# A change to a kernel

A Trainium2 kernel in raw Bass. Each change is traced through the code before it is run; then its result is given, and at the end why.

## The inputs

The reference program's inputs, by name, type and shape:

~~~text
L0_attn_a_x: float32 [1, 1024, 256]
L0_attn_a_norm_w: float32 [256]
L0_attn_a_wq: float32 [2048, 256]
L0_attn_a_wk: float32 [2048, 256]
L0_attn_a_wv: float32 [2048, 256]
L0_attn_a_wo: float32 [256, 2048]
L0_attn_a_qA: float32 [16, 256]
L0_attn_a_qB: float32 [2048, 16]
L0_attn_a_kA: float32 [16, 256]
L0_attn_a_kB: float32 [2048, 16]
L0_attn_a_vA: float32 [16, 256]
L0_attn_a_vB: float32 [2048, 16]
L0_attn_a_oA: float32 [16, 2048]
L0_attn_a_oB: float32 [256, 16]
L0_attn_b_Wq: float32 [256, 2048]
L0_attn_b_Wk: float32 [256, 512]
L0_attn_b_Wv: float32 [256, 512]
L0_attn_b_Wo: float32 [2048, 256]
L0_ffn_gate_w: float32 [16, 256]
L0_ffn_w_gate: float32 [16, 176, 256]
L0_ffn_w_up: float32 [16, 176, 256]
L0_ffn_w_down: float32 [16, 256, 176]
L0_ffn_sw_gate: float32 [352, 256]
L0_ffn_sw_up: float32 [352, 256]
L0_ffn_sw_down: float32 [256, 352]
~~~

## The kernel

This version passes the check below. Parts that the changes do not touch are left out, as marked.

~~~python
from contextlib import ExitStack
import numpy as np
import concourse.bass as bass
from concourse import mybir
F32 = mybir.dt.float32
F32R = mybir.dt.float32r
BF16 = mybir.dt.bfloat16
U32 = mybir.dt.uint32
ALU = mybir.AluOpType
ACT = mybir.ActivationFunctionType
AX = mybir.AxisListType
P = 128
# ... lines 13 to 19 left out
HA = 16
# ... lines 21 to 26 left out
LB_ROWS = 64 + 3 * RANK
OA_ROWS = 96
LB_DONE, OB_DONE = HA, HA + 1
LORA_SCALE = 1.0 / RANK
NG = 8
QPG = 4
# ... lines 33 to 42 left out
LO_AT = XW
SLOT = XW + NC * GU + D
D0_LO_AT = LO_AT + D0_AT
NB = (T * TOPK + NE * (P - 1)) // P
NBP = 48
SHARED_CHUNKS = (128, 128, 96)
NSH = 2 * len(SHARED_CHUNKS)
NM = NSH + NB
SHW = 2 * NC * I_S + len(SHARED_CHUNKS) * D
# ... lines 52 to 58 stand in the diff
RAW_SLOT = (0, 1, 0, 1, 0, 1, 0) + (2, 3, 1, 0) * 2 + (2, 3, 1)
XG_RING = 8
YB_RING = 8
SCATTER_LAG = 2
TILE_ROWS = TOPK * P + TOPK
I32 = mybir.dt.int32
WO_RING = 4
OT_RING = 4
class Sems:
# ... lines 68 to 76 left out
def build(nc, d, out):
    ctx = ExitStack()
    with ctx:
        def sb(name, shape, dt=F32, c=ctx):
            return c.enter_context(nc.sbuf_tensor(name, shape, dt))
        sem = Sems(nc, ctx)
# ... lines 83 to 141 left out
        with own:
            la_s = sb("la_s", [LB_ROWS, NC, P], F32R, own)
            lb_hi = sb("lb_hi", [LB_ROWS, 2, 3 * P], F32R, own)
            lb_lo = sb("lb_lo", [LB_ROWS, 2, 3 * P], F32R, own)
# ... lines 146 to 301 left out
        def after(engine, name, n):
            if not isinstance(n, int) or n > 0:
# ... lines 304 to 323 left out
        def _(sp):
# ... lines 325 to 357 left out
            def ffn(s, before):
                def load(n):
                    r = RAW_SLOT[n]
                    if r in RAW_SLOT[:n]:
                        last = max(m for m in range(n) if RAW_SLOT[m] == r)
                        sp.wait_ge(sem(f"{s}_w_hi"), since(s, "w_hi") + high_parts(last))
                        if last < POOL_LO:
                            sp.wait_ge(sem(f"{s}_w_lo"), since(s, "w_lo") + 2 * (last + 1))
                        else:
                            sp.wait_ge(sem(f"{s}_w_lod"), since(s, "w_lod") + 2 * (last + 1 - POOL_LO))
                    elif r >= 2:
                        sp.wait_ge(sem(f"{s}_gu"), since(s, "gu") + 2 * NSH)
                        sp.wait_ge(sem(f"{s}_logits"), since(s, "logits") + 2)
# ... lines 371 to 395 left out
            sp.wait_ge(sem("f_down"), NSH + 39 + 1)
            sp.dma_start(wvb[:, :, :], d["wvb"]).then_inc(sem("b_wv_loaded"), 16)
            sp.dma_start(wsw[:, :, :], d["wsw"]).then_inc(sem("b_wv_loaded"), 16)
            sp.wait_ge(sem("f_w_lod"), 2 * (N_W - POOL_LO))
# ... lines 400 to 413 left out
            def stack(n, piece, r):
                pair, at = piece // 2 - 1, slice(HALF * (piece % 2), HALF * (piece % 2) + HALF)
                sp.wait_ge(sem("b_lo"), n + 1)
                for part, src, dst, which in ((qt_hi, 0, 0, 0), (qt_lo, 0, 64, 0), (qt_lo, 64, 0, 1), (qt_hi, 64, 64, 1)):
                    sp.dma_start(qh[dst:dst + 64, pair, which, at].bitcast(F32),
                                 part[src:src + 64, r, :].bitcast(F32)).then_inc(
                        sem(f"b_stacked{piece}"), 16)
            def group(g, gp):
                if not (isinstance(g, int) and g == NG - 1):
# ... lines 423 to 427 left out
                    if not (isinstance(g, int) and g >= NG - 2):
# ... lines 429 to 448 left out
        def _(dve):
# ... lines 450 to 457 left out
            def variance(s, half):
                me = sem(f"{s}_ln")
                for t in range(4 * half, 4 * half + 4):
                    dve.wait_ge(me, since(s, "ln") + 4 * half + t + 1)
                    v.bn_aggr(mv[:, t, :], stats[:, t, :]).then_inc(me, 1)
                dve.wait_ge(me, since(s, "ln") + 8 * half + 8)
                four = slice(4 * half, 4 * half + 4)
                ins = v.tensor_scalar(var[:, 0, four], mv[:, four, 1], LN_EPS, None, ALU.add)
                if s == "a":
                    ins.then_inc(sem("a_var_eps"), 1)
                    dve.wait_ge(sem("a_var_eps"), half + 1)
                    ins = v.scalar_tensor_tensor(out=var[:, 1, four], in0=var[:, 0, four], scalar=RMS_EPS,
                                                 in1=mv[:, four, 1], op0=ALU.mult, op1=ALU.add)
                ins.then_inc(sem(f"{s}_var"), 1)
            def normalized(s, half):
                dve.wait_ge(sem(f"{s}_rstd"), since(s, "rstd") + half + 1)
                for t in range(4 * half, 4 * half + 4):
                    v.tensor_scalar(z[:, t, :], x[:, t, :], mv[:, t, 0:1],
                                    rstd[:, 1 if s == "a" else 0, t:t + 1],
                                    ALU.subtract, ALU.mult).then_inc(sem(f"{s}_z"), 1)
# ... lines 478 to 488 left out
            def first_norm():
                for half in range(2):
# ... lines 491 to 493 left out
                    variance("a", half)
                normalized("a", 0)
                weff(0, 0, 4)
                normalized("a", 1)
            def norm_lo(s, half, bank):
                for q in range(2 * half, 2 * half + 2):
                    dve.wait_ge(sem(f"{s}_xt_hi"), since(s, "xt_hi") + q + 1)
                    at = slice(PAD + HALF * (q // 2), PAD + HALF * (q // 2) + HALF)
                    hi = xt_hi[:, q % 2, at].bitcast(F32)
                    if s == "a":
                        ins = v.scalar_tensor_tensor(out=xt_lo[:, q % 2, at], in0=ps[:, bank + q % 2, :],
                                                     scalar=norm_w[:, q % 2:q % 2 + 1], in1=hi,
                                                     op0=ALU.mult, op1=ALU.subtract)
                    else:
                        ins = v.tensor_tensor(xt_lo[:, q % 2, at], ps[:, bank + q % 2, :], hi, ALU.subtract)
                    ins.then_inc(sem(f"{s}_xt_lo"), 1)
            def residual(s, half):
                dve.wait_ge(sem(f"{s}_oacc"), HA * (half + 1))
                for n in range(2):
                    tiles = slice(4 * half + 2 * n, 4 * half + 2 * n + 2)
                    v.tensor_tensor(x[:, tiles, :], x[:, tiles, :],
                                    ps[:, ACC[s][half] + n, :].rearrange("p (t d) -> p t d", t=2),
                                    ALU.add).then_inc(sem(f"{s}_added"), 1)
            def mean_square(s, before, half):
                for t in range(4 * half, 4 * half + 4):
                    dve.wait_ge(sem(f"{before}_added"), t + 1 if before == "f" else t // 2 + 1)
                    v.bn_stats(stats[:, t, :], x[:, t, :]).then_inc(sem(f"{s}_ln"), 1)
# ... lines 521 to 538 left out
            norm_lo("a", 0, 0)
            norm_lo("a", 1, 2)
            def rope_a(h, piece):
                dve.wait_ge(sem("a_qk"), 4 * h + piece + 1)
                after(dve, "a_rot", 4 * h + piece - 1)
# ... lines 544 to 556 left out
            def row_inv(h, n):
                dve.wait_ge(sem("a_exp"), 4 * h + n + 1)
                after(dve, "a_pn", 4 * h + n - 3)
                v.reciprocal(rinv[:, 2 * n:2 * n + 2], rsum[:, 2 * n:2 * n + 2]).then_inc(sem("a_inv"), 1)
            def head_a(i, ip, u):
                for kind, dh, n in steps_a(("weff", "rope", "max", "inv"), i, u):
                    h = 2 * i + u + dh
                    if kind == "weff":
                        if isinstance(h, int) and h < 2:
# ... lines 566 to 575 left out
                if isinstance(i, int) and 0 <= 2 * i + u < 4:
# ... lines 577 to 602 left out
            def picked(s, half):
                four = slice(4 * half, 4 * half + 4)
                picks = slice(4 * half * TOPK, (4 * half + 4) * TOPK)
                dve.wait_ge(sem(f"{s}_logits"), since(s, "logits") + half + 1)
# ... lines 607 to 623 left out
            def out_proj(s, nxt):
# ... lines 625 to 632 left out
                for h in range(HA):
# ... lines 634 to 636 left out
                    elif h == 3:
                        mean_square(nxt, s, 0)
                    elif h == 4:
                        variance(nxt, 0)
                    elif h == 7:
                        normalized(nxt, 0)
# ... lines 643 to 646 left out
                    elif h == 10:
                        norm_lo(nxt, 0, 0)
# ... lines 649 to 651 left out
            def ffn(s, before):
# ... lines 653 to 707 left out
                def w_lo(n, part):
                    w, r = slot(s, n), raw_tile(n)
                    if part == 0:
                        dve.wait_ge(sem(f"{s}_w_hi"), since(s, "w_hi") + high_parts(n) - 1)
                        v.tensor_tensor(w[:, LO_AT:D0_LO_AT], r[:, 0:D0_AT], w[:, 0:D0_AT].bitcast(F32),
                                        ALU.subtract).then_inc(sem(f"{s}_w_lod"), 1)
                    else:
                        dve.wait_ge(sem(f"{s}_w_hi"), since(s, "w_hi") + high_parts(n))
                        v.tensor_tensor(w[:, D0_LO_AT:SLOT], r[:, D0_AT:D1_AT], w[:, D0_AT:D1_AT].bitcast(F32),
                                        ALU.subtract)
                        v.tensor_tensor(w[64:112, D1_AT:XW], r[64:112, D1_AT:XW], w[64:112, D1_AT:XW].bitcast(F32),
                                        ALU.subtract).then_inc(sem(f"{s}_w_lod"), 1)
                def turned_bank(b):
                    return ACC[before][1] if b % 2 else 3
                def x_lo(b):
                    dve.wait_ge(sem(f"{s}_xh"), since(s, "xh") + b + 1)
                    v.tensor_tensor(gx_lo[:, b % 2, :, :].rearrange("p c t -> p (c t)"), ps[:, turned_bank(b), 0:D],
                                    gx_hi[:, b % 2, :, :].rearrange("p c t -> p (c t)").bitcast(F32),
                                    ALU.subtract).then_inc(sem(f"{s}_xl"), 1)
                def shared_mul(k):
                    dve.wait_ge(sem(f"{s}_silu"), since(s, "silu") + k + 1)
                    dve.wait_ge(sem(f"{s}_gu"), since(s, "gu") + 2 * k + 2)
                    if k >= 2:
                        dve.wait_ge(sem(f"{s}_h_hi"), since(s, "h_hi") + k - 1)
                    rows = SHARED_CHUNKS[k % 3]
                    v.tensor_tensor(sh_h[s][0:rows, k % 2, :], ps[0:rows, (2 * k + 1) % 3, :], sh_sg[s][0:rows, k % 2, :],
                                    ALU.mult).then_inc(sem(f"{s}_h"), 1)
                def shared_lo(k):
                    dve.wait_ge(sem(f"{s}_h_hi"), since(s, "h_hi") + k + 1)
                    rows = SHARED_CHUNKS[k % 3]
                    v.tensor_tensor(sh_lo[s][0:rows, k % 2, :], sh_h[s][0:rows, k % 2, :],
                                    sh_hi[s][0:rows, k % 2, :].bitcast(F32), ALU.subtract).then_inc(sem(f"{s}_h_lo"), 1)
                def shared_add(half):
                    dve.wait_ge(sem(f"{s}_down"), since(s, "down") + 3 * half + 3)
                    for n in range(2):
                        tiles = slice(4 * half + 2 * n, 4 * half + 2 * n + 2)
                        v.tensor_tensor(x[:, tiles, :], x[:, tiles, :],
                                        ps[:, ACC[before][half] + n, :].rearrange("p (t d) -> p t d", t=2),
                                        ALU.add).then_inc(sem(f"{s}_shx"), 1)
                def mul(m):
                    dve.wait_ge(sem(f"{s}_silu"), since(s, "silu") + m + 1)
                    if m >= NSH + 2:
                        dve.wait_ge(sem(f"{s}_ht"), since(s, "ht") + m - NSH - 1)
                    u = m % 2
                    v.tensor_tensor(hb[:, u, 0:I_E], ps[:, u, I_E:GU], sg[:, u, :], ALU.mult)
                    v.tensor_tensor(hb[:, u, P + 64:P + 64 + I_E - P], ps[:, u, I_E + P:GU], sg[:, u, P:I_E],
                                    ALU.mult).then_inc(sem(f"{s}_h"), 1)
                def h_lo(m):
                    dve.wait_ge(sem(f"{s}_h_hi"), since(s, "h_hi") + m + 1)
                    v.tensor_tensor(ht_lo[:, m % 2, :, :].rearrange("p c t -> p (c t)"), ps[:, 2, 0:2 * P],
                                    ht_hi[:, m % 2, :, :].rearrange("p c t -> p (c t)").bitcast(F32),
                                    ALU.subtract).then_inc(sem(f"{s}_h_lo"), 1)
                def step(j):
                    if j + 2 < NM:
                        x_lo(j + 2 - NSH)
                    if j + 1 < NM:
                        mul(j + 1)
                    h_lo(j)
                    for n, part in DVE_LO.get(j, ()):
                        w_lo(n, part)
                v.memset(hb[:, :, I_E:P + 64], 0.0)
                v.memset(hb[:, :, I_E + 64:2 * P], 0.0)
                residual(before, 1)
                mean_square(s, before, 1)
                variance(s, 1)
                shared_mul(0)
                normalized(s, 1)
                shared_lo(0)
                shared_mul(1)
                norm_lo(s, 1, ACC[before][1])
# ... lines 778 to 802 stand in the diff
                        dve.wait_ge(sem("b_wv_hi"), 1)
                        v.tensor_tensor(wvb_lo[:, :, :], wvb[:, :, :], wvb_hi[:, :, :].bitcast(F32),
                                        ALU.subtract).then_inc(sem("b_wv_lo"), 1)
                    elif s == "f" and j == NM - 1:
                        dve.wait_ge(sem("b_wv_hi"), 2)
                        v.tensor_tensor(wsw_lo, wsw[:, :, :], wsw_hi.bitcast(F32),
                                        ALU.subtract).then_inc(sem("b_wv_lo"), 1)
                dve.wait_ge(sem(f"{s}_ex"), since(s, "ex") + 1)
                link(v.tensor_reduce(csum[:, :], ex[:, :, :], AX.X, ALU.add))
# ... lines 812 to 815 left out
                for t0 in range(0, NT, 2):
                    for k in range(TOPK):
                        for t in (t0, t0 + 1):
                            if k == 0:
                                dve.wait_ge(sem(f"{s}_{BACK[t0 // 2]}"), F_TOTAL[BACK[t0 // 2]] * (1 + (s == "g")))
                            else:
                                dve.wait_ge(sem(f"{s}_mixed"), since(s, "mixed") + made - (k < TOPK - 1 or t == t0))
                            ins = v.scalar_tensor_tensor(out=x[:, t, :], in0=yg[:, t, D * k:D * k + D],
                                                         scalar=cw[:, t, k:k + 1],
# ... lines 825 to 838 stand in the diff
            def cos_b(n, piece, r=None, bank=7):
                dve.wait_ge(sem("b_raw"), n + 1 - TURNED_BY_PE)
                after(dve, "b_lo", n - 1)
                half = piece % 2
                v.tensor_tensor(ra[:, half if r is None else r, :], ps[:, bank, :], rope[:, 0, HALF * half:HALF * half + HALF],
                                ALU.mult).then_inc(sem("b_cos"), 1)
            def low_b(n, kp, piece, r=None):
                dve.wait_ge(sem("b_hi"), n + 1)
# ... lines 847 to 880 left out
            def head(g, gp, hh):
                for kind, dh, i in steps(("max", "inv", "pt_lo", "o_add", "cos", "low"), g, hh):
# ... lines 883 to 892 left out
                    elif kind == "cos":
                        if isinstance(piece, int) and piece == 6:
# ... lines 895 to 922 left out
            normalized("b", 1)
            first_parts(1)
            first_low(0)
            norm_lo("b", 1, ACC["f"][0])
# ... lines 927 to 941 left out
        def _(pool):
# ... lines 943 to 952 left out
            def w_lo(h, u):
                pool.wait_ge(sem("a_w_hi"), h + 1)
                g_.tensor_tensor(wqk_lo[:, u, :, :, :], wef[:, u, :, 0:2, :], wqk_hi[:, u, :, :, :].bitcast(F32),
                                 ALU.subtract)
                g_.tensor_tensor(wv_lo[:, :, u, :], wef[:, u, :, 2, :], wv_hi[:, :, u, :].bitcast(F32),
                                 ALU.subtract).then_inc(sem("a_w_lo"), 1)
            def la_low():
                pool.wait_ge(sem("a_lr_hi"), 1)
                pool.wait_ge(sem("a_w_lo"), 1)
                rows = slice(64, LB_ROWS)
                g_.tensor_tensor(la_s[rows, :, :], la[rows, :, :], la_s[rows, :, :].bitcast(F32),
                                 ALU.subtract).then_inc(sem("a_lr_lo"), 1)
            def lb_low(h, u):
                pool.wait_ge(sem("a_lr_hi"), h)
                if isinstance(h, int) and h == 2:
                    pool.wait_ge(sem("a_lr_lo"), 1)
                g_.tensor_tensor(lb_lo[:, u, :], lb[:, u, :], lb_hi[:, u, :].bitcast(F32),
# ... lines 970 to 977 stand in the diff
            def oa_low(h):
                pool.wait_ge(sem("a_lr_hi"), OB_DONE + h)
                if h == 0:
                    pool.wait_ge(sem("a_lr_lo"), OB_DONE - 1)
                elif h == 3:
                    pool.wait_ge(sem("a_pn"), 4 * HA)
                    pool.wait_ge(sem("a_rot"), 4 * HA)
                rows = slice(32, 64)
                g_.tensor_tensor(oa_s[rows, h % WO_RING, :], oa[rows, h % WO_RING, :],
                                 oa_s[rows, h % WO_RING, :].bitcast(F32),
                                 ALU.subtract).then_inc(sem("a_lr_lo"), 1)
            def rot(h, u, piece):
                pool.wait_ge(sem("a_mul"), 4 * h + piece + 1)
                if piece == 0:
                    after(pool, "a_scores", 4 * h - 4)
                at = HALF * (piece % 2)
                dst = qr[:, u, at:at + HALF] if piece < 2 else kr[:, u, PAD + at:PAD + at + HALF]
                g_.tensor_tensor(dst, ra[:, piece % 2, :], rb[:, piece % 2, :], ALU.add).then_inc(sem("a_rot"), 1)
            def p_norm(h, n):
                pool.wait_ge(sem("a_inv"), 4 * h + n + 1)
                two = slice(2 * n, 2 * n + 2)
                g_.tensor_tensor(pa[:, two, 0:KW], pa[:, two, 0:KW],
# ... lines 1000 to 1014 stand in the diff
                    elif kind == "w_lo":
                        w_lo(h, (u + dh) % 2)
                    elif kind == "rotate":
                        rot(h, (u + dh) % 2, n)
                    elif kind == "norm":
                        p_norm(h, n)
            all_pairs(pool, head_a)
            for h in range(3, HA):
                oa_low(h)
            pool.wait_ge(sem("a_lr_lo"), OB_DONE + HA - 1)
            def ffn(s):
                def w_lo(n):
                    pool.wait_ge(sem(f"{s}_w_hi"), since(s, "w_hi") + n + 1)
                    if n >= 1:
                        pool.wait_ge(sem(f"{s}_w_lo"), since(s, "w_lo") + 2 * n)
                    if n < N_SH:
                        at = slice(SH_PART * n, SH_PART * n + SH_PART)
                        g_.tensor_tensor(w_sh[:, 1, at], raw_w[:, n, 0:SH_PART], w_sh[:, 0, at].bitcast(F32),
                                         ALU.subtract).then_inc(sem(f"{s}_w_lo"), 2)
                        return
                    w, r = slot(s, n), raw_tile(n)
                    g_.tensor_tensor(w[:, LO_AT:SLOT], r[:, 0:D1_AT], w[:, 0:D1_AT].bitcast(F32),
                                     ALU.subtract).then_inc(sem(f"{s}_w_lo"), 1)
                    pool.wait_ge(sem(f"{s}_w_lo"), since(s, "w_lo") + 2 * n + 1)
                    g_.tensor_tensor(w[64:112, D1_AT:XW], r[64:112, D1_AT:XW], w[64:112, D1_AT:XW].bitcast(F32),
                                     ALU.subtract).then_inc(sem(f"{s}_w_lo"), 1)
# ... lines 1041 to 1055 left out
                for n in range(OUT_SPLITS):
                    w_lo(n)
                pool.wait_ge(sem(f"{s}_w_lo"), since(s, "w_lo") + 2 * OUT_SPLITS)
                norm(s, 1)
                for n in range(OUT_SPLITS, POOL_LO):
                    w_lo(n)
                pool.wait_ge(sem(f"{s}_w_lo"), since(s, "w_lo") + 2 * POOL_LO)
# ... lines 1063 to 1079 left out
            def rot_b(n, piece, r=None):
# ... lines 1081 to 1083 left out
                pool.wait_ge(sem(f"b_swapped{r}"),
                             64 * (n // 2 + 1) - before if isinstance(n, int) else 32 * n + 64 - 32 * half - before)
# ... lines 1086 to 1099 left out
            def head(g, gp, hh):
                for kind, dh, i in steps(("norm", "rotate"), g, hh):
# ... lines 1102 to 1105 left out
                    if hh == QPG - 1 and kind == "norm" and not (isinstance(g, int) and not -1 <= g < NG - 1):
                        if i == V_SPLIT_AT:
                            v_lo_b(g + 1, 1 - gp)
                        if i == W_LO_AT and not (isinstance(g, int) and g >= NG - 2):
# ... lines 1110 to 1130 left out
        def _(act):
# ... lines 1132 to 1148 left out
            def lb_high(h, u):
                act.wait_ge(sem(f"wa_loaded{u}"), loads(h, u, 32))
                after(act, "a_lora", h - 1)
                s_.copy(lb_hi[:, u, :], lb[:, u, :]).then_inc(sem("a_lr_hi"), 1)
            def ob_high():
                act.wait_ge(sem("a_consts"), 48)
                s_.copy(ob_s[:, :], ob[:, :]).then_inc(sem("a_lr_hi"), 1)
            def oa_high(h):
                act.wait_ge(sem(f"a_wo_loaded{h % WO_RING}"), 32 * (h // WO_RING + 1))
                after(act, "a_ol", h - WO_RING + 1)
                s_.copy(oa_s[:, h % WO_RING, :], oa[:, h % WO_RING, :]).then_inc(sem("a_lr_hi"), 1)
# ... lines 1160 to 1192 left out
            def out_weight_hi(s, h):
                if s == "a":
                    act.wait_ge(sem("a_woe"), h + 1)
                    s_.copy(wos_a[:, h, 0, :], woe[:, h % 2, :]).then_inc(sem("a_wo_hi"), 1)
                else:
                    act.wait_ge(sem(f"b_wo_loaded{h % WO_RING}"), 16 * (h // WO_RING + 1))
                    s_.copy(wos_b[:, h, 0, :], wo_b[:, h % WO_RING, :]).then_inc(sem("b_wo_hi"), 1)
            def head_a(i, ip, u):
                if isinstance(i, int) and 2 * i + u == HA:
# ... lines 1202 to 1218 stand in the diff
                    elif kind == "exp":
                        exps(h, (u + dh) % 2, n)
                    elif kind == "pt":
                        pt_out(h, n)
                    elif kind == "o_out":
                        o_out(h, (u + dh) % 2, n)
            all_pairs(act, head_a)
            def out_proj(s, nxt):
                if s == "b":
                    out_hi(s, 0, 0)
                    out_hi(s, 0, 1)
                for h in range(HA):
# ... lines 1231 to 1234 left out
                    if s == "a" and h + 3 < HA:
                        oa_high(h + 3)
                out_hi(s, 1, 0)
                out_hi(s, 1, 1)
                for h in range(HA):
# ... lines 1240 to 1247 left out
                    if h in OUT_SPLIT_AT:
                        expert_hi(nxt, OUT_SPLIT_AT.index(h))
            def expert_hi(s, n, part=0):
                r = RAW_SLOT[n]
                act.wait_ge(sem(f"{s}_raw{r}"), since(s, f"raw{r}") + 16 * (RAW_SLOT[:n].count(r) + 1))
                if N_SH <= n < OUT_SPLITS:
                    act.wait_ge(sem("a_ot_lo" if s == "f" else "b_ot_lo"), HA + (4 * (n - N_SH + 1) if s == "f" else 0))
                elif n >= N_SH:
                    if slot_of(s, n) in HOT_SLOTS:
                        act.wait_ge(sem(f"{s}_rank"), since(s, "rank") + 2)
                    if slot_of(s, n) in (0, 1) + SH_SLOTS[s]:
                        act.wait_ge(sem(f"{s}_down"), since(s, "down") + NSH)
                if n < N_SH:
                    s_.copy(w_sh[:, 0, SH_PART * n:SH_PART * n + SH_PART], raw_w[:, n, 0:SH_PART]).then_inc(sem(f"{s}_w_hi"), 1)
                elif n < POOL_LO:
                    s_.copy(slot(s, n)[:, 0:XW], raw_tile(n)).then_inc(sem(f"{s}_w_hi"), 1)
                else:
                    at = slice(D0_AT, XW) if part else slice(0, D0_AT)
                    s_.copy(slot(s, n)[:, at], raw_tile(n)[:, at]).then_inc(sem(f"{s}_w_hi"), 1)
# ... lines 1267 to 1276 left out
            def ffn(s, before):
                def turned_bank(b):
                    return ACC[before][1] if b % 2 else 3
                def x_hi(b):
                    act.wait_ge(sem(f"{s}_tx"), since(s, "tx") + b + 1)
                    if b >= 2:
                        act.wait_ge(sem(f"{s}_gu"), since(s, "gu") + 2 * NSH + b - 1)
                    s_.copy(gx_hi[:, b % 2, :, :].rearrange("p c t -> p (c t)"),
                            ps[:, turned_bank(b), 0:D]).then_inc(sem(f"{s}_xh"), 1)
                def shared_silu(k):
                    act.wait_ge(sem(f"{s}_gu"), since(s, "gu") + 2 * k + 1)
                    if k >= 2:
                        act.wait_ge(sem(f"{s}_h"), since(s, "h") + k - 1)
                    rows = SHARED_CHUNKS[k % 3]
                    s_.activation(sh_sg[s][0:rows, k % 2, :], ps[0:rows, 2 * k % 3, :], ACT.Silu).then_inc(sem(f"{s}_silu"), 1)
                def shared_hi(k):
# ... lines 1293 to 1296 left out
                    s_.copy(sh_hi[s][0:rows, k % 2, :], sh_h[s][0:rows, k % 2, :]).then_inc(sem(f"{s}_h_hi"), 1)
                def silu(m):
                    act.wait_ge(sem(f"{s}_gu"), since(s, "gu") + NSH + m + 1)
                    s_.activation(sg[:, m % 2, :], ps[:, m % 2, 0:I_E], ACT.Silu).then_inc(sem(f"{s}_silu"), 1)
                def h_hi(m):
                    act.wait_ge(sem(f"{s}_ht"), since(s, "ht") + m - NSH + 1)
                    if m >= NSH + 2:
                        act.wait_ge(sem(f"{s}_down"), since(s, "down") + m - 1)
                    s_.copy(ht_hi[:, m % 2, :, :].rearrange("p c t -> p (c t)"), ps[:, 2, 0:2 * P]).then_inc(
                        sem(f"{s}_h_hi"), 1)
                def y_out(b):
                    act.wait_ge(sem(f"{s}_down"), since(s, "down") + NSH + b + 1)
                    u = b % YB_RING
                    if b >= YB_RING:
                        act.wait_ge(sem(f"{s}_sca{u}"), since(s, f"sca{u}") + 16 * (b // YB_RING))
                    s_.copy(yb[:, u, :], ps[:, ACC[before][0] + b % 2, 0:D]).then_inc(sem(f"{s}_ye"), 1)
                shared_silu(0)
                shared_hi(0)
                shared_silu(1)
                norm(s, 1, ACC[before][1])
                keep_z(s, 1)
                shared_hi(1)
                expert_hi(s, 5)
# ... lines 1320 to 1334 stand in the diff
                    if j + 2 < NM:
                        x_hi(j + 2 - NSH)
                    if j + 1 < NM:
                        silu(j + 1)
                    h_hi(j)
                    if j > NSH:
                        y_out(j - 1 - NSH)
                    for n, part in ACT_HI.get(j, ()):
                        expert_hi(s, n, part)
# ... lines 1344 to 1356 left out
            def raw_b(n, g, piece, bank=7):
# ... lines 1358 to 1360 left out
                if earlier >= 2 and not (isinstance(n, int) and n < 6):
# ... lines 1362 to 1376 left out
            def v_hi_b(g, gp):
                if isinstance(g, int) and g == 0:
# ... lines 1379 to 1401 left out
            def head(g, gp, hh):
                for kind, dh, i in steps(("exp", "pt_hi", "o_low", "raw", "high"), g, hh):
# ... lines 1404 to 1411 left out
                    elif kind == "raw":
                        raw_b(piece, g + 1 + dh, i)
                        if i == 5 and not (isinstance(g, int) and g + 1 + dh >= NG - 1):
# ... lines 1415 to 1417 left out
                    if hh == QPG - 1 and not (isinstance(g, int) and not -1 <= g < NG - 1):
                        if (kind, i) == ("exp", V_SPLIT_AT - 1):
                            v_hi_b(g + 1, 1 - gp)
                    if isinstance(g, int) and (g, hh, kind) == (-1, QPG - 1, "exp") and i < 2:
# ... lines 1422 to 1441 left out
            norm("b", 0, ACC["f"][1])
            first_high(0)
            norm("b", 1, ACC["f"][0])
# ... lines 1445 to 1462 left out
        def _(pe):
# ... lines 1464 to 1479 left out
            def xt(part, c, a, n):
                return (xt_hi, xt_lo)[part][:, c, PAD + a:PAD + a + n]
# ... lines 1482 to 1491 left out
            def lora(h, i, u):
                pe.wait_ge(sem("a_lr_lo"), h)
# ... lines 1494 to 1496 left out
                for c in range(NC):
                    mm(ps[:, c, 0:3 * P], la_s[:, c, :], lb_hi[:, u, :], True, False)
                    last = mm(ps[:, c, 0:3 * P], la_s[:, c, :], lb_lo[:, u, :], False, True)
                last.then_inc(sem("a_lora"), 1)
            def qk(h, u, piece):
# ... lines 1502 to 1505 left out
                elif isinstance(h, int) and h == 0:
                    pe.wait_ge(sem("a_xt_lo"), 2 * piece + 2)
                elif not (isinstance(h, int) and h == HA - 1):
# ... lines 1509 to 1529 left out
            def scores_a(h, u, n):
                if n == 0:
                    pe.wait_ge(sem("a_rot"), 4 * h + 4)
# ... lines 1533 to 1542 left out
            def turn_a(h, n):
                pe.wait_ge(sem("a_pn"), 4 * h + n + 1)
                after(pe, "a_pt", 4 * h + n - 1)
                if isinstance(h, int) and h == 0 and n == 0:
# ... lines 1547 to 1561 left out
            def low_rank_a(h):
                pe.wait_ge(sem("a_lr_lo"), OB_DONE + h)
                after(pe, "a_woe", h - 1)
                mm(ps[:, h % 2, 0:D], oa_s[:, h % WO_RING, :], ob_s[:, :]).then_inc(sem("a_ol"), 1)
            def head_a(i, ip, u):
                if isinstance(i, int) and 2 * i + u == HA - 1:
# ... lines 1568 to 1571 left out
                for kind, dh, n in steps_a(("lora", "qk", "values", "scores", "turn", "products"), i, u):
                    h = 2 * i + u + dh
                    if kind == "lora":
                        if not (isinstance(h, int) and h < 2):
# ... lines 1576 to 1587 left out
            def logits(s, half):
                pe.wait_ge(sem(f"{s}_xt_lo"), since(s, "xt_lo") + 2 * half + 2)
                if half == 0:
                    pe.wait_ge(sem(f"{s}_wg_lo"), since(s, "wg_lo") + 1)
                for t in range(4 * half, 4 * half + 4):
                    last = three(ps[:, 3, NE * t:NE * t + NE], lambda c, a: xt(a, c, P * t, P),
                                 lambda c, b: (wg_hi, wg_lo)[b][:, c, :])
                last.then_inc(sem(f"{s}_logits"), 1)
            def out_proj(s, nxt):
                def step(half, h):
# ... lines 1598 to 1601 left out
                    for m in range(4):
                        o = ps[:, ACC[s][half] + m // 2, D * (m % 2):D * (m % 2) + D]
# ... lines 1604 to 1612 left out
                for h in range(HA):
# ... lines 1614 to 1618 left out
                    elif h == 11:
                        logits(nxt, 0)
            out_proj("a", "f")
            def ffn(s, before):
                def ranks():
                    pe.wait_ge(sem(f"{s}_kc"), since(s, "kc") + 32)
                    pe.wait_ge(sem(f"{s}_chosen"), since(s, "chosen") + 2)
                    every = chosen[:, :, :].rearrange("p t e -> p (t e)")
                    t_.matmul(ps[:, 3, 128:256], upper, every, start=True, stop=False, skip_group_check=True)
                    for t in range(NT - 1):
                        rest = NT - 1 - t
                        t_.matmul(ps[:, 3, 128 + NE * (t + 1):256].rearrange("p (t e) -> p t e", e=NE), ones,
                                  chosen[:, t, :].unsqueeze(1).broadcast_to([P, rest, NE]),
                                  start=False, stop=t == NT - 2, skip_group_check=True)
                    for t in range(NT):
                        last = t_.matmul(ps[:, 3, 256:272], ones, chosen[:, t, :], start=t == 0, stop=t == NT - 1,
                                         skip_group_check=True)
                    last.then_inc(sem(f"{s}_rank"), 1)
# ... lines 1637 to 1650 left out
                def weights(n, part):
                    if part == 0:
                        pe.wait_ge(sem(f"{s}_w_lo"), since(s, "w_lo") + 2 * min(n + 1, POOL_LO))
                    if n >= POOL_LO:
                        pe.wait_ge(sem(f"{s}_w_lod"), since(s, "w_lod") + 2 * (n - POOL_LO) + part + 1)
                def shared_gate_up(k):
                    half, c = divmod(k, 3)
                    rows = SHARED_CHUNKS[c]
                    if k == 0:
                        pe.wait_ge(sem(f"{s}_w_lo"), since(s, "w_lo") + 2 * N_SH)
# ... lines 1661 to 1667 left out
                    if k >= 1:
                        pe.wait_ge(sem(f"{s}_silu"), since(s, "silu") + k)
                    product((2 * k + 1) % 3, I_S).then_inc(sem(f"{s}_gu"), 1)
                def shared_down(k):
                    half, c = divmod(k, 3)
                    rows = SHARED_CHUNKS[c]
                    pe.wait_ge(sem(f"{s}_h_lo"), since(s, "h_lo") + k + 1)
                    for m in range(4):
                        o = ps[:, ACC[before][half] + m // 2, D * (m % 2):D * (m % 2) + D]
                        for n, (a, w) in enumerate(((0, 0), (0, 1), (1, 0))):
                            ins = t_.matmul(o, (sh_hi, sh_lo)[a][s][0:rows, k % 2, P * m:P * m + P],
                                            w_sh[0:rows, w, SH_DOWN + D * c:SH_DOWN + D * c + D],
                                            start=c == 0 and n == 0 and m % 2 == 0, stop=c == 2 and n == 2,
                                            skip_group_check=True)
                    ins.then_inc(sem(f"{s}_down"), 1)
                def operand(m, at, n):
                    return w_ex[:, bass.ds(offset[m] + at, n)]
                def turned_bank(b):
                    return ACC[before][1] if b % 2 else 3
# ... lines 1687 to 1696 left out
                def gate_up(m):
                    b = m - NSH
                    weights(N_SH + min(b, NE - 1), 0)
                    pe.wait_ge(sem(f"{s}_xl"), since(s, "xl") + b + 1)
                    pe.wait_ge(sem(f"{s}_h"), since(s, "h") + m - 1)
                    three(ps[:, m % 2, 0:GU], lambda c, a: (gx_hi, gx_lo)[a][:, b % 2, c, :],
                          lambda c, b: operand(m, LO_AT * b + GU * c, GU)).then_inc(sem(f"{s}_gu"), 1)
                def find_expert(m):
                    b = m - NSH
# ... lines 1706 to 1708 left out
                def turn_h(m):
                    pe.wait_ge(sem(f"{s}_h"), since(s, "h") + m + 1)
                    pe.wait_ge(sem(f"{s}_h_lo"), since(s, "h_lo") + m)
# ... lines 1712 to 1714 left out
                def down(m):
                    pe.wait_ge(sem(f"{s}_h_lo"), since(s, "h_lo") + m + 1)
                    b = m - NSH
                    weights(N_SH + min(b, NE - 1), 1)
                    o = ps[:, ACC[before][0] + b % 2, 0:D]
                    if b < 2:
                        pe.wait_ge(sem(f"{s}_shx"), since(s, "shx") + 2)
                    else:
                        pe.wait_ge(sem(f"{s}_ye"), since(s, "ye") + b - 1)
                    u = m % 2
                    mm(o, ht_hi[:, u, 0, :], operand(m, D0_AT, D), True, False)
                    mm(o, ht_hi[:, u, 0, :], operand(m, D0_LO_AT, D), False, False)
                    mm(o, ht_lo[:, u, 0, :], operand(m, D0_AT, D), False, False)
                    mm(o, ht_hi[:, u, 1, :], operand(m, D1_AT, D), False, False)
                    mm(o, ht_lo[:, u, 1, :], operand(m, D1_AT, D), False, True).then_inc(sem(f"{s}_down"), 1)
                shared_gate_up(0)
# ... lines 1731 to 1754 stand in the diff
                    if j + 1 < NM:
                        gate_up(j + 1)
                    if j + 2 < NM:
                        find_expert(j + 2)
                    turn_h(j)
                    if j > NSH:
                        down(j - 1)
                down(NM - 1)
                if s == "f":
                    pe.wait_ge(sem("f_added"), 4)
                    keep_warm(16)
                    norm("b", 0, ACC["f"][1])
# ... lines 1767 to 1816 left out
            def turn(h, par, s):
                after(pe, "b_pt_lo", CHB * h + s - 1)
                if isinstance(h, int) and h == 0 and s == 0:
# ... lines 1820 to 1848 left out
            def head(g, gp, hh):
                for kind, dh, i in steps(("scores", "turn", "products", "proj"), g, hh):
                    h = QPG * g + hh + dh
                    if kind == "scores":
                        scores(h, *head_at(g, gp, hh, dh), i)
                        if isinstance(g, int) and (g, hh) == (-1, QPG - 1) and i in (1, 2):
# ... lines 1855 to 1870 left out
            norm("b", 1, ACC["f"][0])
# ... lines 1872 to 1904 left out
def steps(kinds, g, hh):
    found = []
    for kind in kinds:
        piece = kind in PIECES
        for n, due in enumerate(DUE[kind]):
            if piece:
                behind, at = divmod(due - 10000 * hh, 10000 * QPG)
                if at >= 10000:
                    continue
                exists = not isinstance(g, int) or 0 <= g + behind * -1 < NG - 1
            else:
                behind, at = divmod(due, 10000)
                exists = not isinstance(g, int) or 0 <= QPG * g + hh - behind < QPG * NG
            if exists:
                found.append((at, kind, -behind, n))
    return [step[1:] for step in sorted(found)]
DUE_A = {
# ... lines 1922 to 1932 left out
    "o_out": [6909, 10401],
    "lora": [-23336],
    "weff": [-26505],
    "lb_hi": [-38200],
    "lb_lo": [-31600],
    "w_hi": [-22148],
    "w_lo": [-20996],
    "values": [-5947, -5197, -5193, -4867, -4660],
# ... lines 1941 to 1946 stand in the diff
        for n, due in enumerate(DUE_A[kind]):
            if kind in PAIRED:
                behind, at = divmod(due - 10000 * u, 20000)
                if at >= 10000:
                    continue
# ... lines 1952 to 1958 stand in the diff
def head_at(g, gp, hh, dh):
    dg, hh = divmod(hh + dh, QPG)
    return g + dg, (gp + dg) % 2, hh
def pieces_before(g, hh):
    done = sum(due < 10000 * hh + DUE["products"][8] for due in DUE["proj"])
    return 6 * g + 6 + (0 if isinstance(g, int) and g == NG - 1 else done)
def heads_before(hh, piece):
    return hh + (DUE["proj"][piece] % 10000 - DUE["products"][11]) // 10000 + 1
# ... lines 1967 to 1969 left out
V_SPLIT_AT, W_LO_AT = 3, 6
OT_ALL = {"a": 2 * HA, "b": 2 * QPG * NG}
OT_READY = {"a": 2, "b": 4}
ACC = {"a": (6, 4), "f": (6, 4), "b": (4, 6), "g": (4, 6)}
CB_SIZE = 2848 + 2 * P
CF_SIZE = 282 + NBP
OUT_SPLIT_AT = (3, 5, 10, 12, 15)
OUT_SPLITS = len(OUT_SPLIT_AT)
# ... lines 1978 to 1984 stand in the diff
    return n + 1 + max(0, n + 1 - POOL_LO)
FIRST_PIECES = (0, 2, 1, 3, 4, 5)
FIRST_BANKS = (0, 2, 0, 2, 6, 7)
VALUE_BANKS = (4, 5, 4, 5, 4, 5, 4, 5)
TURNED_BY_PE = 4
def uses(u, ring):
    return len(range(u, NB, ring))
BACK = ("raw0", "raw1", "consts", "kc")
F_TOTAL = {"ln": 2 * NT, "var": 2, "rstd": 2, "z": NT, "zt": 4, "xt_hi": 4, "xt_lo": 4,
           "consts": 48, "kc": 48, "wg_hi": 1, "wg_lo": 1, "logits": 2, "chosen": 2, "rank": 2, "hot": 2,
           "idx": 4, "route": 34, "ex": 1, "raw0": 16 * RAW_SLOT.count(0) + 16, "raw1": 16 * RAW_SLOT.count(1) + 16,
           "raw2": 16 * RAW_SLOT.count(2), "raw3": 16 * RAW_SLOT.count(3),
           "w_hi": 2 * N_W - POOL_LO, "w_lo": 2 * POOL_LO, "w_lod": 2 * (N_W - POOL_LO), "zs": 32, "gu": NM + NSH, "silu": NM, "h": NM, "ht": NB,
           "h_hi": NM, "h_lo": NM, "down": NM, "shx": 4, "tx": NB, "xh": NB, "xl": NB, "ye": NB, "mixed": 3 * NT,
# ... lines 1999 to 2001 left out
def since(s, name):
    used = HA // 2 * 32 if name in ("raw2", "raw3") else 0
    return used + (F_TOTAL[name] if s == "g" else 0)
# ... lines 2005 to 2014 left out
def kernel(**inputs):
# ... lines 2016 to 2029 left out
    for at in (0, 64):
# ... lines 2031 to 2035 left out
    for at in (0, 64):
# ... lines 2037 to 2040 left out
    for at in (0, 32, 64):
# ... lines 2042 to 2063 left out
    def rows(*parts):
        flat = np.concatenate([np.asarray(part, f).reshape(1, -1) for part in parts], 1)
# ... lines 2066 to 2089 left out
~~~

## The check

Each version is built for the chip and then run in the instruction-level simulator with its race detector on. The run must end, and the outputs must be finite and agree with the reference within bounds. A version can fail by a data race, a semaphore race, a deadlock, NaN or inf, wrong values, a read of memory that it has not written, or a refusal by the build. The simulator fills memory that was never written with NaN and refuses most reads of bytes that still belong to an earlier tile.

## Change 1, to the kernel above

~~~diff
--- before.py
+++ after.py
@@ -52,7 +52,7 @@
 SH_PART = SHW // 2
 SH_DOWN = 2 * NC * I_S
 N_W = N_SH + NE
-POOL_LO = 7
+POOL_LO = 6
 FIRST_SLOT = {"f": 2, "g": 8}
 SH_SLOTS = {"f": (10, 11), "g": (4, 5)}
 HOT_SLOTS = (13, 14, 15)
@@ -778,25 +778,27 @@
                 shared_lo(1)
                 picked(s, 1)
                 shared_mul(2)
-                shared_lo(2)
                 starts()
                 places()
                 hot(0)
                 hot(1)
                 shared_mul(3)
+                shared_lo(2)
+                shared_mul(4)
                 shared_lo(3)
-                shared_mul(4)
-                shared_lo(4)
                 tables()
                 experts()
+                shared_lo(4)
+                shared_add(0)
+                w_lo(POOL_LO, 0)
+                w_lo(POOL_LO, 1)
                 shared_mul(5)
+                x_lo(0)
                 shared_lo(5)
+                mul(NSH)
                 shifted()
-                shared_add(0)
                 shared_add(1)
-                x_lo(0)
                 x_lo(1)
-                mul(NSH)
                 for j in range(NSH, NM):
                     step(j)
                     if s == "f" and j == NM - 2:
@@ -825,14 +827,15 @@
                                                          in1=x[:, t, :], op0=ALU.mult, op1=ALU.add)
                             ins.then_inc(sem(f"{s}_added") if k == TOPK - 1 else sem(f"{s}_mixed"), 1)
                             made += k < TOPK - 1
-                    if s == "f":
-                        if t0 == 2:
-                            mean_square("b", "f", 0)
-                            variance("b", 0)
-                        elif t0 == 4:
-                            normalized("b", 0)
+                        if s == "f" and k == 1:
+                            if t0 == 4:
+                                normalized("b", 0)
+                            elif t0 == 6:
+                                norm_lo("b", 0, ACC["f"][1])
+                    if s == "f" and t0 == 2:
+                        mean_square("b", "f", 0)
+                        variance("b", 0)
             ffn("f", "a")
-            norm_lo("b", 0, ACC["f"][1])
             mean_square("b", "f", 1)
             variance("b", 1)
             dve.wait_ge(sem("b_consts"), 32)
@@ -970,8 +973,6 @@
                                  ALU.subtract).then_inc(sem("a_lr_lo"), 1)
             def ob_low():
                 pool.wait_ge(sem("a_lr_hi"), LB_DONE)
-                pool.wait_ge(sem("a_pn"), 4 * HA - 7)
-                pool.wait_ge(sem("a_rot"), 4 * HA - 3)
                 rows = slice(64, OA_ROWS)
                 g_.tensor_tensor(ob_s[rows, :], ob[rows, :], ob_s[rows, :].bitcast(F32),
                                  ALU.subtract).then_inc(sem("a_lr_lo"), 1)
@@ -1000,15 +1001,17 @@
                                  rinv[:, two].unsqueeze(2).broadcast_to([P, 2, KW]),
                                  ALU.mult).then_inc(sem("a_pn"), 1)
             def head_a(i, ip, u):
-                if isinstance(i, int) and 2 * i + u == HA - 2:
-                    ob_low()
-                    for h in range(3):
-                        oa_low(h)
-                    pool.wait_ge(sem("a_lr_lo"), OB_DONE + 2)
                 for kind, dh, n in steps_a(("w_lo", "lb_lo", "rotate", "norm"), i, u):
                     h = 2 * i + u + dh
                     if kind == "lb_lo":
-                        if not (isinstance(h, int) and h < 2):
+                        if isinstance(h, int) and h > HA:
+                            pool.wait_ge(sem("a_pn"), 4 * (h - 3))
+                            pool.wait_ge(sem("a_rot"), 4 * min(h - 2, HA))
+                            if h == HA + 1:
+                                ob_low()
+                            oa_low(h - HA - 1)
+                            pool.wait_ge(sem("a_lr_lo"), OB_DONE + h - HA - 1)
+                        elif not (isinstance(h, int) and (h < 2 or h == HA)):
                             if isinstance(h, int) and h == 2:
                                 la_low()
                             lb_low(h, (u + dh) % 2)
@@ -1202,17 +1205,17 @@
                     for h in range(2):
                         out_hi("a", 0, h)
                         out_weight_hi("a", h)
-                if isinstance(i, int) and 2 * i + u == HA - 2:
-                    ob_high()
-                    for h in range(3):
-                        oa_high(h)
                 for kind, dh, n in steps_a(("w_hi", "lb_hi", "v_out", "exp", "pt", "o_out"), i, u):
                     h = 2 * i + u + dh
                     if kind == "w_hi":
                         if not (isinstance(h, int) and h == 0):
                             w_hi(h, i + (u + dh) // 2, (u + dh) % 2)
                     elif kind == "lb_hi":
-                        if not (isinstance(h, int) and h < 2):
+                        if isinstance(h, int) and h > HA:
+                            if h == HA + 1:
+                                ob_high()
+                            oa_high(h - HA - 1)
+                        elif not (isinstance(h, int) and (h < 2 or h == HA)):
                             lb_high(h, (u + dh) % 2)
                     elif kind == "v_out":
                         v_out(i + dh, (ip + dh) % 2, n)
@@ -1320,15 +1323,16 @@
                 shared_silu(2)
                 shared_hi(2)
                 shared_silu(3)
-                expert_hi(s, 6)
+                expert_hi(s, POOL_LO, 0)
+                shared_silu(4)
+                expert_hi(s, POOL_LO, 1)
                 shared_hi(3)
-                shared_silu(4)
                 shared_hi(4)
                 shared_silu(5)
+                x_hi(0)
                 shared_hi(5)
-                x_hi(0)
+                silu(NSH)
                 x_hi(1)
-                silu(NSH)
                 for n, part in ACT_HI.get(NSH - 1, ()):
                     expert_hi(s, n, part)
                 for j in range(NSH, NM):
@@ -1731,24 +1735,24 @@
                 shared_gate_up(1)
                 norm(s, 1, ACC[before][1])
                 shared_down(0)
+                logits(s, 1)
                 shared_gate_up(2)
-                logits(s, 1)
+                ranks()
                 shared_down(1)
-                ranks()
                 shared_gate_up(3)
-                shared_down(2)
                 shared_gate_up(4)
                 table(0)
                 table(1)
+                shared_down(2)
                 shared_down(3)
                 shared_gate_up(5)
-                shared_down(4)
-                shared_down(5)
                 find_expert(NSH)
                 find_expert(NSH + 1)
                 turn_x(0)
+                shared_down(4)
+                gate_up(NSH)
+                shared_down(5)
                 turn_x(1)
-                gate_up(NSH)
                 for j in range(NSH, NM):
                     if j + 2 < NM:
                         turn_x(j + 2 - NSH)
@@ -1941,6 +1945,7 @@
     "v_out": [-6442, -5984, -5916, -4629, -3917],
 }
 PAIRED = ("values", "v_out")
+FACTORS = ("lb_hi", "lb_lo")
 def steps_a(kinds, i, u):
     found = []
     for kind in kinds:
@@ -1952,7 +1957,7 @@
                 exists = not isinstance(i, int) or 0 <= i - behind < HA // 2
             else:
                 behind, at = divmod(due, 10000)
-                exists = not isinstance(i, int) or 0 <= 2 * i + u - behind < HA
+                exists = not isinstance(i, int) or 0 <= 2 * i + u - behind < (HA + 4 if kind in FACTORS else HA)
             if exists:
                 found.append((at, kind, -behind, n))
     return [step[1:] for step in sorted(found)]
@@ -1978,7 +1983,9 @@
 ACT_HI, DVE_LO = {}, {}
 for n in range(POOL_LO, N_W):
     for part in range(2):
-        at = NSH + 5 * (2 * (n - POOL_LO) + part) // 8
+        if n == POOL_LO:
+            continue
+        at = NSH + 5 * (2 * (n - POOL_LO - 1) + part) // 8
         ACT_HI[at - 1] = ACT_HI.get(at - 1, ()) + ((n, part),)
         DVE_LO[at] = DVE_LO.get(at, ()) + ((n, part),)
 def high_parts(n):
~~~

### Trace

1. Hunks in order.
 - `POOL_LO` 7→6: expert load 6 moves from Pool to DVE. It touches `w_hi`, `w_lo`, `w_lod` counts.
 - DVE `ffn`: `shared_lo`, `shared_mul`, `shared_add`, `x_lo(0)`, `mul(NSH)` and `shifted` reordered; two `w_lo(POOL_LO, ·)` added.
 - DVE tail: `normalized("b", 0)` and `norm_lo("b", 0, …)` move inside the combine loop (banks 4, 5; `z`, `xt_lo`).
 - Pool `ob_low` loses two waits; Pool and ACT `head_a` spread `ob`/`oa` splits over three steps through `lb_lo`/`lb_hi` (`a_lr_hi`, `a_lr_lo`, `a_pn`, `a_rot`).
 - ACT `ffn`: load 6 in two parts; `x_hi(0)` and `silu(NSH)` earlier.
 - PE `ffn`: `logits`, `ranks`, downs, `gate_up(NSH)` moved (banks 0–7).
 - `steps_a`: range HA+4 for `FACTORS`.
 - `ACT_HI`/`DVE_LO`: load 6 skipped, formula shifted by one.

2. Do the split counts agree? `RAW_SLOT` has 18 entries, so N_W is 18 and, with NE 16, N_SH is 2. Pool increments `w_lo` by 2 for loads 0 and 1 and by 1+1 for loads 2–5: 12 = `2 * POOL_LO`. ACT increments `w_hi` 6 + 2·12 = 30 = `2 * N_W - POOL_LO`. DVE increments `w_lod` 24. For load 6, `high_parts(6)` is 8, so DVE part 0 waits for 7 and part 1 for 8, which ACT's two `expert_hi(s, POOL_LO, ·)` supply. The new table formula gives load 7 part 0 at NSH, as the old one did with POOL_LO 7; every later entry is unchanged. The counts agree.

3. Who reuses load 6's raw tile? It is raw slot 0, next reused by load 10. There `last` = 6 is no longer below POOL_LO, so SP waits `w_hi` 8 and `w_lod` 2: both DVE parts are done. PE block 4 calls `weights(6, 0)`: `w_lo` 12, `w_lod` 1; `weights(6, 1)` waits for 2. Both reads are covered. The DVE subtraction `w[64:112, …]` has both SBUF inputs starting at partition 64, so the quadrant rule is kept.

4. Shared-phase buffers, two slots by k%2. DVE now runs mul3, lo2, mul4, lo3, …, lo4, …, mul5, x_lo0, lo5. mul4 overwrites `sh_h` slot 0 after lo2, its last DVE reader; mul5 overwrites slot 1 after lo3. The ACT readers are held by `h_hi` k−1. `sh_sg` slot reuse is held by the `h` wait in `shared_silu`. `shared_hi`'s waits are left out.

5. PSUM banks of the shared gates. `shared_gate_up(4)` writes bank 2, then bank 0. Bank 2 held the up product of k=2, read by `shared_mul(2)`. Formerly `shared_down(2)` stood before `shared_gate_up(4)`; its `h_lo` wait for 3 implied mul2. Now it stands after. Is there still a wait before the first product? The printed second-product wait, `silu` k = 4, comes after ACT's hi2 and so implies mul2, but it covers bank 0 only. Lines 1661 to 1667, which hold the first product and anything before it, are left out. This cannot be closed from print; it remains a risk and is not a finding.

6. `gate_up(6)` writes bank 0 and waits for `h` 5 = mul4, which was that bank's up reader. Meanwhile silu5 reads bank 1 and mul5 bank 2, both distinct. `gate_up(7)` writes bank 1 and waits for `h` 6, mul5, which followed silu5. `turn_h(6)` writes bank 2 and waits for `h` 7 and `h_lo` 6. `down(6)` writes bank 6 or 4 and waits for `shx` 2, the whole of `shared_add(0)`. These all hold.

7. Does any cycle appear?
 - logits(1) needs norm_lo half 1, behind mul1, behind gate_up 1: earlier on PE.
 - ranks needs picked(1), which precedes mul2 and needs only lo1 and logits.
 - gate_up 4 needs silu3; ACT reaches it after hi2, behind mul2.
 - hi3 needs mul3; lo3 needs hi3; down 3 needs lo3; gate_up 5 follows; silu5 follows hi4, behind mul4.
 - mul5 needs gate_up 5. DVE `w_lo(6)` before it needs ACT's `expert_hi(6)`, issued before hi3, with raw load 6 behind Pool's load 4.
 - x_lo0 needs x_hi0, after silu5, needing turn_x(0), after gate_up 5.
 - gate_up(6) needs x_lo0; down 5 needs lo5, after x_lo0; hi5 needs mul5.
 - mul(6) needs silu(6), before x_hi(1) on ACT; shared_add(1) needs down 5, already past. turn_x(1) is last.
 
 No cycle in the printed waits. `shifted()` now follows `x_lo(0)`; its body and what the gather waits for are left out.

8. Bank 3: logits, ranks, `table(0)`, `table(1)`, then turn_x(0). ranks waits for `chosen` 2, so picked has read the logits. Whether `shifted` reads bank 3 after turn_x(0) rests on its unprinted body.

9. Attention tail. `divmod(-38200, 10000)` = (−4, 1800); `divmod(-31600, 10000)` = (−4, 8400). So h = 2i+u+4, and the new range admits 16 to 19: step 12 gives 16, skipped; steps 13, 14, 15 give 17, 18, 19, that is oa 0, 1, 2; step 16 would give 20, not below HA+4. The old bound made `i` an int wherever h≥16 was to be suppressed, so the new tests see ints.

10. Counts there. la is 1 and lb 2–15 bring `a_lr_hi` to 15; ob makes 16 = LB_DONE; oa(0) makes 17 = OB_DONE. `a_lr_lo` mirrors it, and `pool.wait_ge(sem("a_lr_lo"), OB_DONE + h - HA - 1)` asks 17, 18, 19 after each split. In the same step `ob_low` and `oa_low` on Pool wait for ACT's `a_lr_hi` (LB_DONE, OB_DONE + h), so the producer comes first.

11. Can Pool block on its own counts? At h=17 it waits for `a_pn` 56 and `a_rot` 60, both Pool increments. The removed waits demanded 57 and 61 at the start of step 14, so those were issued by the end of step 13. If exactly one of each falls after 8400, then 56, 60, 64 and 60, 64, 64 match the three steps. The norm and rotate due lists are left out, but the numbers are consistent. The two waits removed from `ob_low` are replaced by these in front of it.

12. DVE combine. `mixed` 3·NT means TOPK is 4, so k == 1 exists and is not the last. `made` counts only `mixed`, so the inserted calls do not shift its waits. `mean_square("b","f",0)` runs after t0=2, when `f_added` reaches 4. `normalized("b",0)` needs `b_rstd`, after variance. At t0=6, `norm_lo("b",0)` waits for `b_xt_hi`; PE's norm b 0 is gated by `pe.wait_ge(sem("f_added"), 4)`, already satisfied. ACT's norm b 0 cannot be behind variance b 1, since the old order put norm_lo before it; a wait on later `f_added` would lie in unprinted lines.

13. Weighing. No printed line yields a fault. Residual risks, first to last met: Pool's self-waits, the bank 2 wait before `shared_gate_up(4)`, `shifted`'s inputs. The riskiest new access with a printed closure is `gate_up(NSH)` writing bank 0 while the shared phase still runs, closed by `pe.wait_ge(sem(f"{s}_h"), since(s, "h") + m - 1)`. The forecast is a pass, with a race at bank 2 the likeliest alternative.

Verdict before the run: it passes the check (chance of passing: 66 in 100).

### Result

The version failed with a data race.

~~~text
RaceCondition: Single-core race (core 0)
WRITE(sh_h_f) without proper synchronization with prior op READ(sh_h_f) which is DVE instruction #815, but this WRITE is only synchronized with DVE instructions through #812.
Prior Instruction I-1934 : DVE TensorTensor wait:S[f_h_hi]>=3 out=[dt.float32r@sh_lo_f_set:[[1024, 96], [1, 512]]] in=[dt.float32@sh_h_f_set:[[1024, 96], [1, 512]], dt.float32@sh_hi_f_set:[[1024, 96], [1, 512]]] op=AluOpType.subtract  update:S[f_h_lo]++1
Current Instruction I-1938 : DVE TensorTensor wait:S[f_h_hi]>=3 out=[dt.float32@sh_h_f_set:[[1024, 128], [1, 512]]] in=[dt.float32@ps_set:[[4096, 128], [1, 512]], dt.float32@sh_sg_f_set:[[1024, 128], [1, 512]]] op=AluOpType.mult  update:S[f_h]++1
~~~

## Trying a fix

Prior I-1934 is `shared_lo(2)`: 96 rows, its own wait `f_h_hi` 3, reading slot 0 of `sh_h`. Current I-1938 is `shared_mul(4)`: 128 rows, its own printed wait also `f_h_hi` 3, writing that slot. The hunk that puts `shared_lo(2)` between `shared_mul(3)` and `shared_mul(4)` set it off. Formerly `shared_lo(3)` stood before `shared_mul(4)`; its `h_hi` wait for 4 followed `shared_mul(3)`, itself after `shared_lo(2)`. Now `h_hi` 3 covers only ACT's reader, and DVE order is no completion wait, so step 4's "after lo2" does not suffice. A repair must wait for `h_lo` k-1 before the write. Putting it in `shared_mul` keeps the new order and covers both slots; k=5 already inherits `shared_lo(3)` through `shared_down(3)` and `shared_gate_up(5)`.

~~~diff
--- before.py
+++ after.py
@@ -730,4 +730,5 @@
                     if k >= 2:
                         dve.wait_ge(sem(f"{s}_h_hi"), since(s, "h_hi") + k - 1)
+                        dve.wait_ge(sem(f"{s}_h_lo"), since(s, "h_lo") + k - 1)
                     rows = SHARED_CHUNKS[k % 3]
                     v.tensor_tensor(sh_h[s][0:rows, k % 2, :], ps[0:rows, (2 * k + 1) % 3, :], sh_sg[s][0:rows, k % 2, :],
~~~

`shared_lo` 0 to 5 raise `h_lo` one by one, so k=4 waits for 3, which is I-1934's own increment. For k from 2 to 5 the counted `shared_lo(k - 2)` is issued earlier on DVE, so no cycle arises, and `since` offsets the second pass. No memory is added. The remaining risk is a second fault hidden behind this one, in `shifted`, the load 6 split or the combine loop, whose unprinted lines cannot be closed; a pass is likelier. Chance of passing: 80 in 100.

The patched version passed the check.

The run confirms the missing order on `sh_h`; the patched version was not run on a chip. The patch cures the fault and keeps the change's order; only k = 4 needed the wait. "The hunk that puts `shared_lo(2)` between `shared_mul(3)` and `shared_mul(4)` set it off" is incomplete: the PE move of `shared_down(2)` was needed too. "its `h_hi` wait for 4 followed `shared_mul(3)`" guesses at `shared_hi`'s left-out waits. "A repair must wait for `h_lo` k-1 before the write" is too strict if it means a wait in `shared_mul`: by the printed lines, leaving `shared_down(2)` before `shared_gate_up(4)` would also restore the order, at the price of that part of the change.

## Why change 1 failed

In the kernel before the change, printed lines closed this reuse. `shared_mul(4)` waits for `gu` 2·4 + 2 = 10, raised by `shared_gate_up(4)`. On PE that stood behind `shared_down(2)`, which waits for `h_lo` k + 1 = 3, the increment of `shared_lo(2)`. The change moves `shared_down(2)` behind `shared_gate_up(4)`, so the printed lines no longer make `gu` 10 imply `h_lo` 3. Lines 1661 to 1667 of `shared_gate_up` are left out; that no wait there closes the gap is shown by the message, not by print.

The deciding rule comes from the message: DVE program order alone does not count as synchronization. The wait for `h_lo` supplies the order at the buffer itself.

Harm on a chip was not tested and is unclear. The Trainium skill's VectorE page says the DRAIN does not make a same-engine read-after-write safe; here the order at stake is a write after a read.

The trace in hindsight. Step 4 went wrong: "mul4 overwrites `sh_h` slot 0 after lo2, its last DVE reader". It took issue order on DVE as completion order and named no wait. The `shared_mul` of the failing version waits only on `silu`, `gu` and `h_hi`; none is raised by `shared_lo`.

Step 5 held the missing piece: it saw that `shared_down(2)` with its `h_lo` wait for 3 had moved behind `shared_gate_up(4)`, but applied that only to PSUM bank 2, not to `sh_h`.

The same sentence of step 4, "mul5 overwrites slot 1 after lo3", reached a safe case for a poor reason: the cover is `gu` 12, not queue order. Likewise `shared_mul(2)` and `shared_mul(3)` are covered through `shared_down(0)` and `shared_down(1)`. Only k = 4 lost its cover.

Step 13 carried the error on: "No printed line yields a fault" passes over the printed waits of `shared_mul`, and its list of risks does not name `sh_h`.

The bank 2 doubt was a risk, not a finding. The patched version alters no PE line, and its run reported no race there.

To carry over. When a block is moved on one engine, list the waits that other engines inherited through it: here `shared_down(2)` moving past `shared_gate_up(4)` took from `shared_mul(4)` the printed order after the DVE read of the slot it overwrites. Close a two-slot buffer's reuse with a wait that implies the last reader's completion, either on its own semaphore or through other engines as `gu` does for k = 2, 3 and 5, or with an explicit drain, and not with DVE queue order alone.
